# A change to a kernel

A Trainium2 kernel in raw Bass. Each change is traced through the code before it is run; then its result is given, and at the end why.

## The inputs

The reference program's inputs, by name, type and shape:

~~~text
x: float32 [16, 64, 256]
ctx_1024: float32 [16, 1601, 256]
L0_xattn_Wq: float32 [256, 256]
L0_xattn_bq: float32 [256]
L0_xattn_Wk: float32 [256, 256]
L0_xattn_bk: float32 [256]
L0_xattn_Wv: float32 [256, 256]
L0_xattn_bv: float32 [256]
L0_xattn_Wo: float32 [256, 256]
L0_xattn_bo: float32 [256]
L0_xattn_w1: float32 [64, 3]
L0_xattn_b1: float32 [64]
L0_xattn_w2: float32 [64, 64]
L0_xattn_b2: float32 [64]
L0_xattn_w3: float32 [1, 64]
L0_xattn_b3: float32 [1]
L0_attn_ln_g: float32 [256]
L0_attn_ln_b: float32 [256]
L0_attn_mix_w: float32 [256, 1, 3]
L0_attn_mix_b: float32 [256]
L0_attn_Wi: float32 [256, 256]
L0_attn_bi: float32 [256]
L0_attn_Wsin: float32 [256, 64]
L0_attn_bsin: float32 [64]
L0_attn_Wd: float32 [256, 64]
L0_attn_bd: float32 [64]
L0_attn_Wsel: float32 [256, 64]
L0_attn_bsel: float32 [64]
L0_attn_Wso: float32 [64, 256]
L0_attn_bso: float32 [256]
L0_attn_Wg: float32 [256, 256]
L0_attn_bg: float32 [256]
L0_attn_Wout: float32 [256, 256]
L0_attn_bout: float32 [256]
L0_ffn_w_gate: float32 [704, 256]
L0_ffn_w_up: float32 [704, 256]
L0_ffn_w_down: float32 [256, 704]
~~~

## The kernel

This version passes the check below. Parts that the changes do not touch are left out, as marked.

~~~python
from contextlib import ExitStack
import concourse.bass as bass
from concourse import mybir
ALU = mybir.AluOpType
ACT = mybir.ActivationFunctionType
AX = mybir.AxisListType
F32 = mybir.dt.float32
F32R = mybir.dt.float32r
I32 = mybir.dt.int32
P = 128
B = 16
SQ = 64
D = 256
DB = D // P
NTOK = B * SQ
TILES = NTOK // P
H = 16
HD = D // H
SK = 1601
NPAIR = H // 2
PPB = NPAIR // DB
QT4 = H // 4
TW = 4 * SQ
CH = [(0, 400), (400, 400), (800, 400), (1200, 401)]
NCH = len(CH)
CW = max(w for _, w in CH)
KTILES = (SK + P - 1) // P
KLAST = SK - (KTILES - 1) * P
GW = H // DB * SQ
S1U = NCH * NPAIR
S2U = KTILES * DB
VU = (KTILES + 1) // 2
DH = 64
SD = 64
FF = 704
FT = (FF + P - 1) // P
FLAST = FF - (FT - 1) * P
FC = FF // 2
QB = 16
EPS = 1e-5
NPR = 3
NKF = 2
LOG_T_MAX = 2.302585092994046
LOG_T_MIN = -LOG_T_MAX
STEPS = S1U
SQ_ACT = [u for u in range(S1U) if u % 4 == 3 or 1 <= u < 12]
SQ_DVE = [u for u in range(S1U) if u not in SQ_ACT]
HALF = P // 2
def before(u):
    return (u - 3, 0) if u >= 3 else ((S1U - 3, S1U - 2, S1U - 1)[(u + 1) % 3], 1)
PJ_PLAN = [(0, ("k", 4, 0)), (2, ("v", 4, 0)), (4, ("m", 0)), (6, ("m", 1)), (7, ("m", 2)), (8, ("k", 5, 0)),
           (10, ("v", 5, 0)), (12, ("k", 6, 0)), (14, ("v", 6, 0)), (16, ("k", 0, 1)), (18, ("v", 0, 1)),
           (20, ("k", 1, 1)), (22, ("v", 1, 1)), (24, ("k", 2, 1)), (26, ("v", 2, 1)), (28, ("k", 3, 1)),
           (30, ("v", 3, 1))]
N_M = sum(w[0] == "m" for _, w in PJ_PLAN)
N_OLD = sum(w[0] != "m" and w[-1] == 0 for _, w in PJ_PLAN)
N_NEW = len(PJ_PLAN) - N_M - N_OLD
CTX_AT = {3: (5, 0), 9: (6, 0), 13: (0, 1), 17: (1, 1), 21: (2, 1), 25: (3, 1), 29: (4, 1)}
UNTIL = [(lo + w - 1) // (2 * P) for lo, w in CH]
Q_AT = 12
MASK_AT = [13, 15]
Q_AT0, MASK_AT0 = 23, [25, 26]
S2_AT = [13 + v * 25 // (S2U - 1) for v in range(S2U)]
STATS_AT = [1, 3, 8, 9, 10]
W_AT, C_AT, GELU_AT = 2, 9, 5
DEN_AT = 9
FIN_AT = [10, 11]
Q2_AT = [10, 11]
COL = {}
for _n, _w in [("bq", 2), ("bk", 2), ("bv", 2), ("b1", 1), ("b2", 1), ("b3", 1), ("ln_g", 2), ("ln_b", 2),
               ("mix_w", 6), ("mix_b", 2), ("bi", 2), ("bsin", 1), ("bd", 1), ("bsel", 1), ("bso", 2), ("bg", 2)]:
    COL[_n] = sum(w for _, w in COL.values()), _w
NCOL = sum(w for _, w in COL.values())
CST = {"half": (0, 2), "par": (2, 2), "head": (4, QT4 * H)}
NCST = 4 + QT4 * H
QN = 10
WQ_CALLS = 6
WT_USES = 9
TL_USES = 15
NCONST, NLATE = 12, 8
SC_DIFF, SC_VAR, SC_CLIP, SC_Q2S, SC_N = 2, 11, 12, 17, 20
KS_N = 5
FIN_PV, FIN_N = 4, 7
SETUP_HALVES = 5
SETUP_MV = SETUP_LN = SETUP_HALVES + 2 * TILES
WQ_SLOT = {0: {2: 0, 8: 1, 14: 2, 20: 3}, 1: {10: 4, 16: 5}}
W_SLOT = {1: {8: 0, 11: 1, 14: 2, 17: 3, 20: 4, 23: 5}, 2: {8: 6, 11: 7, 14: 8}}
T_AT = {"wo": 12, "h_t": 18, "state": 21, "u": 23, "g": 25, "y": 27, "out": 29, "x_t": 36, "gate0": 38, "up0": 41,
        "gate1": 43, "up1": 46, "h_t0": 54, "h_t1": 56, "down": 58}
LN_AT = [14, 16, 31]
QUANT_AT = {LN_AT[2] + 1: (0, range(0, 5)), LN_AT[2] + 2: (0, range(5, 10)),
            **{T_AT["up1"] + 2 + i: (1, range(2 * i, 2 * i + 2)) for i in range(5)}}
TD_STEPS = ["x1a", "x1", "bn2", "ag2", "xin", "bn3", "base", "ag3", "h0", "c1g0", "c1g1", "c2g0", "c2g1", "c3g0",
            "c3g1", "dec", "dec2", "drive", "selh", "zero", "scan", "ss", "gg", "y0", "y1", "zm", "zt", "x2a", "x2",
            "bn4", "ag4", "xn4", "gate0", "up0", "gate1", "up1", "outs"]
TD = {n: i for i, n in enumerate(TD_STEPS)}
TD_N = len(TD_STEPS)
TA_STEPS = ["ht0", "ht1", "xst", "dec", "sel", "u0", "u1", "g0", "g1", "xq", "th0", "th1", "hq0", "hq1"]
TA = {n: i for i, n in enumerate(TA_STEPS)}
TA_N = len(TA_STEPS)
class Slot:
    def __init__(self, it, r, b=None):
        self.it, self.r, self.b = it, r, b
        self.first = 1 if b is None else 0
        self.par = r % 2
        self.tail = b is None or b >= 3
    def lin(self, k, c=0):
        return self.it * (2 * k) + (2 * k * self.first + k * self.r + c)
    def tile(self, k, c=0):
        return self.it * k + (c - k + k * self.first)
    def prev(self):
        if self.b is None:
            return Slot(self.it, self.r - 1)
        return Slot((self.b - 2) // 2, 1 + (self.b - 2) % 2, self.b - 1)
    def unit(self, step, lag):
        return (self, step - lag) if step >= lag else (self.prev(), STEPS + step - lag)
    def second(self, step, lag):
        at, s = (step - lag, self)
        if at < S2_AT[0]:
            at, s = STEPS + at, self.prev()
        return s, (S2_AT.index(at) if at in S2_AT else S2U)
    def td(self, name):
        return self.tile(TD_N, 1 if name is None else TD[name] + 2)
    def ta(self, name):
        return self.tile(TA_N, TA[name] + 1)
    def tl(self, use):
        return self.tile(TL_USES, use + 1)
    def qc(self, call):
        return self.tile(2 * QN, QN * (WQ_CALLS + call + 1))
    def q32(self, off):
        return self.it * 32 + 32 * ((self.r + off) // 2 + 1 + self.first)
    def loads(self, w, off):
        return self.it * (16 * VU) + 16 * (VU * self.first + (VU * (self.r + off) + w) // 2 + 1)
    def place(self, w, off):
        return (self.par + off + w) % NKF
    def q_at(self):
        return Q_AT0 if self.b == -1 else Q_AT
    def mask_at(self):
        return MASK_AT0 if self.b == -1 else MASK_AT
    def has(self, lo, hi):
        return self.b is None or lo <= self.b <= hi
    def pj(self, n):
        if self.b is None:
            return self.lin(N_M + N_OLD + N_NEW, N_NEW + N_OLD + N_NEW - (N_M + N_OLD + N_NEW) + n)
        full = N_M + N_OLD + N_NEW
        if self.b == -1:
            return n
        if self.b == 0:
            return N_NEW + n
        if self.b <= B - 1:
            return N_NEW + N_OLD + N_NEW + full * (self.b - 1) + n
        return N_NEW + N_OLD + N_NEW + full * (B - 2) + N_M + N_OLD + n
    def after(self, what):
        return next(use + 1 for _, use, w in self.plan() if w == what)
    def plan(self):
        got = []
        for step, what in PJ_PLAN:
            if what[0] == "m":
                ok = self.has(1, B)
            elif what[-1] == 0:
                ok = self.has(0, B - 1)
            else:
                ok = self.has(-1, B - 2)
            if ok:
                got.append((step, self.pj(len(got)), what))
        return got
def need(eng, sem, value):
    if isinstance(value, int) and value <= 0:
        return
    eng.wait_ge(sem, value)
def run(eng, slot):
    for b in (-1, 0, 1, 2):
        slot(Slot((b - 1) // 2, 1 + (b - 1) % 2, b))
    with eng.Fori(0, B // 2 - 2) as it:
        slot(Slot(it, 1))
        slot(Slot(it, 2))
    for b in range(B - 1, B + 3):
        slot(Slot((b - 1) // 2, 1 + (b - 1) % 2, b))
def build(nc, t, q_dram, out):
    ctx = ExitStack()
    with ctx:
        def sb(name, shape, dt=F32):
            return ctx.enter_context(nc.sbuf_tensor(name, shape, dt))
        def ps(name):
            return ctx.enter_context(nc.psum_tensor(name, [P, 512], F32))
        def sem(name):
            return ctx.enter_context(nc.semaphore(name))
# ... lines 188 to 192 left out
        wo = sb("wo", [P, DB, D])
        wkv = sb("wkv", [P, 2, 2, DB, D], F32R)
# ... lines 195 to 209 left out
        stage = sb("stage", [P, NKF, DB, 2 * P])
        cr = sb("cr", [P, NKF, 2, DB, 2 * P], F32R)
# ... lines 212 to 248 left out
        def part(n):
            taken[0] += n
            return late[:, taken[0] - n:taken[0]]
# ... lines 252 to 272 left out
        ctx_hi, ctx_lo = sem("ctx_hi"), sem("ctx_lo")
# ... lines 274 to 279 left out
        setup = sem("setup")
# ... lines 281 to 298 left out
        def col(name, k=0, n=P):
            return cols[0:n, COL[name][0] + k:COL[name][0] + k + 1]
        def cs(name, k=0):
            return cst[:, CST[name][0] + k:CST[name][0] + k + 1]
        block = ctx.enter_context(nc.Block())
        def span(start, size):
            return slice(start, start + size) if isinstance(start, int) else bass.ds(start, size)
        @block.sync
        def _(sp):
            def rowblocks(name):
                return t[name].rearrange("(c p) n -> p c n", p=P)
            sp.dma_start(xs[:, :, :], rowblocks("x")).then_inc(consts_in, 16)
            for w, n in ((wq, "wq"), (wk, "wk"), (wv, "wv"), (wo, "wo")):
                sp.dma_start(w[:, :, :], rowblocks(n)).then_inc(consts_in, 16)
            for w, n in ((ident, "ident"), (blockmask, "blockmask"), (cst, "cst"), (cols, "cols"),
                         (w2s, "w2"), (w3b, "w3b")):
                sp.dma_start(w[:, :], t[n]).then_inc(consts_in, 16)
            sp.dma_start(w1b[:, :, :], t["w1b"]).then_inc(consts_in, 16)
            def load_context(w, place, batch):
                lo = 2 * P * w
                n = min(2 * P, SK - lo)
                sp.dma_start(stage[:, place, :, 0:n], t["ctx"][batch, :, lo:lo + n]
                             .rearrange("a (c p) k -> p (a c) k", p=P)).then_inc(ctx_in[place], 16)
            for w in range(NKF):
                load_context(w, w, slice(0, 1))
# ... lines 324 to 326 left out
            def load_queries(par, start):
                for i in range(2):
                    sp.dma_start(qst[par][HALF * i:HALF * i + HALF, :, :],
                                 q_dram[:, span(start, SQ)].rearrange("(t p) n -> p t n", p=HALF)
                                 ).then_inc(q_in[par], 16)
            load_queries(0, 0)
            for w, n in ((gate_raw, "gate"), (up_raw, "up"), (down_raw, "down"), (wi, "wi"), (wg2, "wg2"),
                         (wout, "wout")):
                sp.dma_start(w[:, :, :], rowblocks(n)).then_inc(late_in, 16)
            sp.dma_start(wso[:, :], t["wso"]).then_inc(late_in, 16)
            sp.dma_start(wst[:, :, :, :].rearrange("p a c n -> p (a c) n"), rowblocks("wst")).then_inc(late_in, 16)
            def slot(s):
                if s.tail and s.r == 1:
                    need(sp, wt_out, WT_USES)
                    need(sp, td, s.td(None))
                    sp.dma_start(xt[:, :], t["x"][span(s.tile(P), P), :]).then_inc(xt_in, 16)
                for w in range(VU):
                    if s.b is None or -1 <= s.b <= B - 2:
# ... lines 345 to 348 left out
                        if s.b != -1 or w >= NKF:
                            need(sp, ctx_lo, s.lin(VU, VU + w - 1))
                            load_context(w, s.place(w, 1), span(s.lin(1, 1), 1))
                    if w == VU - 2 and s.tail and s.r == 2:
                        need(sp, td, s.td("outs"))
                        sp.dma_start(out[span(s.tile(P), P), :], outs[:, :]).then_inc(out_done, 16)
                if s.b == 2:
                    sp.wait_ge(wt_out, WT_USES)
                    sp.dma_start(rows[:, :, :], t["rows"]).then_inc(out_done, 16)
            run(sp, slot)
            sp.wait_ge(out_done, 16 * TILES + 16)
        @block.tensor
        def _(pe):
            pe.wait_ge(consts_in, 16 * NCONST)
            banks = [s1p[0], s1p[1], s1p[2], s2p[0]]
            for k in range(4):
                g, half = k % 2, k // 2
                pe.wait_ge(setup, SETUP_LN + 4 * (half + 1))
                for j in range(4):
                    mm = nc.tensor.transpose(banks[k][:, P * j:P * j + P], xn[:, 4 * half + j, P * g:P * g + P],
                                             ident[:, :])
                mm.then_inc(setup_pe, 1)
            for k in range(4):
                g, half = k % 2, k // 2
                pe.wait_ge(setup_act, 4)
                for d in range(DB):
                    mm = nc.tensor.matmul(banks[k][:, :], wq[:, d, P * g:P * g + P],
                                          xnt[:, d, 512 * half:512 * half + 512], start=(d == 0), stop=(d == DB - 1))
                mm.then_inc(setup_pe, 1)
            pe.wait_ge(setup_act, 8)
            def project(s, use, what):
                need(pe, pj_free, use)
                if what[0] == "m":
                    n = what[1]
                    if n == 0:
                        need(pe, sc, s.lin(SC_N, SC_VAR - SC_N))
                        for i in range(2):
                            for f in range(3):
                                mm = nc.tensor.matmul(pjp[0:DH, NPAIR * i:NPAIR * i + NPAIR], w1m[:, f, i, :],
                                                      feat[1 - s.par][:, f, :], start=(f == 0), stop=(f == 2))
                    elif n == 1:
                        mm = nc.tensor.matmul(pjp[:, 0:H], w2s[:, :], hid[:, 0, :], start=True, stop=True)
                    else:
                        mm = nc.tensor.matmul(pjp[:, 0:H], w3b[:, :], hid[:, 1, :], start=True, stop=True)
                else:
                    _, w, off = what
                    need(pe, ctx_lo, s.lin(VU, VU * off + w + 1))
                    parts = [(0, 0, 0), (0, 0, 1), (0, 1, 0), (0, 1, 1), (1, 0, 0), (1, 0, 1)]
                    c = cr[:, s.place(w, off), :, :, :]
                    if what[0] == "k":
                        n = 2 * P if w < VU - 1 else KLAST + KLAST % 2
                        for g in range(DB):
                            for cp, wp, d in parts:
                                mm = nc.tensor.matmul(pjp[:, 2 * P * g:2 * P * g + n], wkv[:, 0, wp, d, P * g:P * g + P],
                                                      c[:, cp, d, 0:n], start=(cp + wp + d == 0),
                                                      stop=((cp, d) == (1, 1)))
                    else:
                        for j in range(min(2, KTILES - 2 * w)):
                            m = P if 2 * w + j < KTILES - 1 else KLAST
                            for cp, wp, d in parts:
                                mm = nc.tensor.matmul(pjp[0:m, D * j:D * j + D], c[:, cp, d, P * j:P * j + m],
                                                      wkv[:, 1, wp, d, :], start=(cp + wp + d == 0),
                                                      stop=((cp, d) == (1, 1)))
                mm.then_inc(pj_full, 1)
            def scores(s, u):
# ... lines 414 to 418 left out
                if p == 0:
                    for done in (k_hi, k_lo, k_lo2):
                        need(pe, done, s.lin(VU, UNTIL[c] + 1))
                if u == (NCH - 1) * NPAIR:
                    need(pe, ks_ready, s.lin(KS_N, KS_N))
# ... lines 424 to 447 left out
            def probs(g, k):
                return acc[:, g, :] if k == 0 else pring[:, (DB * k + g - DB) % NPR, :]
# ... lines 450 to 462 left out
            def denominators(s):
                need(pe, p_added, s.lin(S2U - DB, -(S2U - DB)))
                for j in range(PPB):
                    for g in range(DB):
                        mm = nc.tensor.matmul(pvp[32 * j:32 * j + 32, 2 * P + P * g:2 * P + P * g + P], ones[:, :],
                                              acc[:, g, P * j:P * j + P], start=False, stop=True,
                                              skip_group_check=True)
                mm.then_inc(den_done, 1)
            def weights(use):
                if use == 0:
                    pe.wait_ge(late_in, 16 * NLATE)
                if use < 6:
                    raw = (gate_raw, up_raw)[use // 3]
                    pe.wait_ge(qc, QN * (2 * (use // 3) + (1 if use % 3 == 0 else 2)))
                    need(pe, wt_out, use)
                    k = use % 3
                    for d in range(DB):
                        for j in range(2):
                            mm = nc.tensor.transpose(tlp[:, 2 * P * d + P * j:2 * P * d + P * j + P],
                                                     raw[:, 2 * k + j, P * d:P * d + P], ident[:, :])
                else:
                    pe.wait_ge(qc, QN * 6)
                    need(pe, wt_out, use)
                    k = use - 6
                    for j in range(2):
                        m = min(P, FF - P * (2 * k + j))
                        for d in range(DB):
                            mm = nc.tensor.transpose(tlp[0:m, D * j + P * d:D * j + P * d + P],
                                                     down_raw[:, d, P * (2 * k + j):P * (2 * k + j) + m], ident[:, :])
                mm.then_inc(wt_full, 1)
            def tail(s, pos):
                def blocks(w, rhs, bias_free):
                    for g in range(DB):
                        for d in range(DB):
                            last = nc.tensor.matmul(tlp[:, P * g:P * g + P], w[:, d, P * g:P * g + P], rhs[:, d, :],
                                                    start=(d == 0), stop=(d == DB - 1))
                    return last
# ... lines 500 to 595 left out
        def _(act):
            banks = [s1p[0], s1p[1], s1p[2], s2p[0]]
            for k in range(4):
                g, half = k % 2, k // 2
                act.wait_ge(setup_pe, k + 1)
                nc.scalar.activation(xnt[:, g, 512 * half:512 * half + 512], banks[k][:, :],
                                     ACT.Identity).then_inc(setup_act, 1)
            act.wait_ge(setup, SETUP_HALVES)
            for k in range(4):
                g, half = k % 2, k // 2
# ... lines 606 to 608 left out
            def project(s, use, what):
                if what[0] == "v" or what == ("m", 2):
                    return
                need(act, pj_full, use + 1)
                if what[0] == "m":
                    n = what[1]
                    nc.scalar.activation(hid[:, n, :], pjp[0:DH, 0:H], ACT.Gelu,
                                         bias=col("b1" if n == 0 else "b2", 0, DH)).then_inc(pj_free, 1)
                    return
                _, w, off = what
                m = 2 * P if w < VU - 1 else KLAST
                if w == 0:
                    need(act, ks_ready, s.lin(KS_N, KS_N))
                for done in (k_lo, k_lo2):
                    need(act, done, s.lin(VU, VU * off + w + 1 - NKF))
                for g in range(DB):
                    mm = nc.scalar.activation(kf[:, s.place(w, off), g, 0:m], pjp[:, 2 * P * g:2 * P * g + m],
                                              ACT.Identity, bias=col("bk", g), accum_out=ksum[:, g, w:w + 1])
                mm.then_inc(pj_free, 1)
            def split_context(s, w, off):
                need(act, ctx_in[s.place(w, off)], s.loads(w, off))
                if w < NKF:
                    need(act, pj_full, s.after(("v", VU + w - NKF, 0)) if s.has(0, B) else 0)
                elif ("v", w - NKF, off) in [what for _, _, what in s.plan()]:
                    need(act, pj_full, s.after(("v", w - NKF, off)))
                else:
                    need(act, pj_full, s.prev().after(("v", w - NKF, 1)))
                nc.scalar.activation(cr[:, s.place(w, off), 0, :, :], stage[:, s.place(w, off), :, :],
                                     ACT.Identity).then_inc(ctx_hi, 1)
            def exp1(s, u):
                c, p = u // NPAIR, u % NPAIR
                w = CH[c][1]
                need(act, s1_max, s.lin(S1U, u + 1))
                was, back = before(u)
                if was in SQ_DVE:
                    need(act, s1_sq, s.lin(len(SQ_DVE), SQ_DVE.index(was) + 1 - len(SQ_DVE) * back))
                else:
                    need(act, s1_sqa, s.lin(len(SQ_ACT), SQ_ACT.index(was) + 1 - len(SQ_ACT) * back))
                nc.scalar.activation(ering[:, u % 3, 0:w], s1p[u % 3][:, 0:w], ACT.Exp,
                                     bias=negm[s.par][:, p, c:c + 1],
                                     accum_out=s1c[s.par][:, p, c:c + 1]).then_inc(s1_exp, 1)
            def squares(s, u):
                c, p = u // NPAIR, u % NPAIR
                e = ering[:, u % 3, 0:CH[c][1]]
                need(act, s1_exp, s.lin(S1U, u + 1))
                nc.scalar.activation(e, e, ACT.Square, accum_out=s2c[s.par][:, p, c:c + 1]).then_inc(s1_sqa, 1)
            def exp2(s, v):
                k, g = v // DB, v % DB
                m = P if k < KTILES - 1 else KLAST
                need(act, s2_full, s.lin(S2U, v + 1 - S2U))
                if k == 0:
                    need(act, den_done, s.lin(1, -1))
                    dst = acc[:, g, :]
                else:
                    need(act, p_added, s.lin(S2U - DB, v - DB - NPR + 1 - (S2U - DB)))
                    need(act, pv_done, s.lin(S2U, (v - NPR if v - NPR >= DB else v - NPR - DB) + 1 - S2U))
                    dst = pring[0:m, (v - DB) % NPR, :]
                nc.scalar.activation(dst, s2p[v % 2][0:m, :], ACT.Exp).then_inc(s2_exp, 1)
            def weights(use):
                act.wait_ge(wt_full, use + 1)
                if use < 6:
                    dst = (gate_t, up_t)[use // 3]
                    lo = 2 * P * (use % 3)
                    w = min(2 * P, FF - lo)
                    nc.scalar.activation(dst[:, :, lo:lo + w],
                                         tlp[:, :].rearrange("p (d n) -> p d n", d=DB)[:, :, 0:w],
                                         ACT.Identity).then_inc(wt_out, 1)
                elif use < 8:
                    k = 2 * (use - 6)
                    nc.scalar.activation(down_t[:, k:k + 2, :].rearrange("p a b -> p (a b)"), tlp[:, :],
                                         ACT.Identity).then_inc(wt_out, 1)
                else:
                    nc.scalar.activation(down_t[:, 4, :], tlp[:, 0:D], ACT.Identity)
                    nc.scalar.activation(down_t[0:FLAST, 5, :], tlp[0:FLAST, D:2 * D],
                                         ACT.Identity).then_inc(wt_out, 1)
            def tail(s, pos):
# ... lines 685 to 714 left out
                elif pos == T_AT["h_t0"] + 1:
                    need(act, tl_full, s.tl(12))
                    nc.scalar.activation(hqt[:, 0:4, :].rearrange("p a b -> p (a b)"), tlp[:, :],
                                         ACT.Identity).then_inc(ta, 1)
                elif pos == T_AT["h_t1"] + 1:
                    need(act, tl_full, s.tl(13))
                    nc.scalar.activation(hqt[:, 4, :], tlp[:, 0:P], ACT.Identity)
                    nc.scalar.activation(hqt[0:FLAST, 5, :], tlp[0:FLAST, P:2 * P], ACT.Identity).then_inc(ta, 1)
            def slot(s):
                plan = {step: (use, what) for step, use, what in s.plan()}
                for step in range(STEPS):
# ... lines 726 to 740 left out
                    if s_.has(0, B - 1) and u in SQ_ACT:
                        squares(s_, u)
                    s_, at = s.unit(step, 1)
                    uses = {step_: (use, what) for step_, use, what in s_.plan() if what[0] == "k"}
                    if at in uses:
                        project(s_, *uses[at])
                    if step in CTX_AT and s.has(*((-1, B - 2) if CTX_AT[step][1] else (0, B - 1))):
                        split_context(s, *CTX_AT[step])
                    if s.b in W_SLOT and step - 1 in W_SLOT[s.b]:
                        weights(W_SLOT[s.b][step - 1])
# ... lines 751 to 754 left out
            run(act, slot)
        @block.gpsimd
        def _(pool):
            nc.gpsimd.memset(powh[:, :], -0.5)
            nc.gpsimd.memset(epst[:, :], EPS).then_inc(setup_pool, 1)
            pool.wait_ge(setup_pool, 1)
            pool.wait_ge(setup, SETUP_MV)
            nc.gpsimd.tensor_tensor(rstd[:, :], mv[:, :, 1], epst[:, :], ALU.add).then_inc(setup_pool, 1)
            pool.wait_ge(setup_pool, 2)
            nc.gpsimd.tensor_tensor(rstd[:, :], rstd[:, :], powh[:, :], ALU.pow).then_inc(setup_pool, 1)
            def slot(s):
                for step in range(STEPS):
                    if step == Q2_AT[0] and s.has(1, B):
                        need(pool, sc, s.lin(SC_N, 0))
                        need(pool, s2_full, s.lin(S2U, -S2U))
                        nc.gpsimd.tensor_tensor(shift[:, :, :], ident[:, :].unsqueeze(1).to_broadcast([P, NPAIR, P]),
                                                r8[:, 2, :].unsqueeze(2).to_broadcast([P, NPAIR, P]),
                                                ALU.mult).then_inc(q2_pool, 1)
                    if step == Q2_AT[1] and s.has(1, B):
                        nc.gpsimd.tensor_tensor(
                            q2bd[:, 1, :, :].rearrange("p t (h q) -> p t h q", h=4),
                            q_lo[:, :, :].bitcast(F32).unsqueeze(2).to_broadcast([P, QT4, 4, SQ]),
                            blockmask[:, :].unsqueeze(1).unsqueeze(3)
                            .to_broadcast([P, QT4, 4, SQ]), ALU.mult).then_inc(q2_pool, 1)
                    if step in s.mask_at() and s.has(-1, B - 2):
                        part = s.mask_at().index(step)
                        need(pool, s1_full, s.lin(S1U, 0))
                        need(pool, q_split, s.lin(2, 3 + part))
                        nc.gpsimd.tensor_tensor(
                            qbd[1 - s.par][:, part, :, :].rearrange("p t (h q) -> p t h q", h=4),
                            (q_hi, q_lo)[part][:, :, :].bitcast(F32).unsqueeze(2).to_broadcast([P, QT4, 4, SQ]),
                            blockmask[:, :].unsqueeze(1).unsqueeze(3)
                            .to_broadcast([P, QT4, 4, SQ]), ALU.mult).then_inc(qbd_ready, 1)
                    s_, v = s.second(step, 2)
                    if s_.has(1, B) and DB <= v < S2U:
                        k, g = v // DB, v % DB
                        m = P if k < KTILES - 1 else KLAST
                        need(pool, s2_exp, s_.lin(S2U, v + 1 - S2U))
                        if k == 1:
                            need(pool, pv_done, s_.lin(S2U, v - 1 - S2U))
                        else:
                            need(pool, p_added, s_.lin(S2U - DB, v - 3 - (S2U - DB)))
                        a = acc[0:m, g, :]
                        nc.gpsimd.tensor_tensor(a, a, pring[0:m, (v - DB) % NPR, :], ALU.add).then_inc(p_added, 1)
                    s_, at = s.unit(step, 2)
                    for at_, use, what in s_.plan():
                        if at_ == at and what[0] == "k":
                            _, w, off = what
                            lo = 2 * P * w
                            m = min(2 * P, SK - lo)
                            k = kst[(s_.par + off) % 2]
                            need(pool, k_hi, s_.lin(VU, VU * off + w + 1))
                            if s.tail and s.r == 1:
                                need(pool, tg, s.tile(6, 2 * sum(at < step for at in LN_AT)))
                            if s.has(1, B):
                                need(pool, q2_pool, s.lin(2, sum(at <= step for at in Q2_AT) - 2))
                            if s.has(-1, B - 2):
                                need(pool, qbd_ready, s.lin(2, 2 + sum(at <= step for at in s.mask_at())))
                            if s.has(1, B):
                                n1, n2 = (sum(at + 2 <= k for at in S2_AT[DB:]) for k in (step, STEPS + step))
                                need(pool, p_added, s.lin(S2U - DB, n1 + n2 - 2 * (S2U - DB)))
                            nc.gpsimd.tensor_tensor(k[HALF:P, 0::2, lo:lo + m],
                                                    kf[0:HALF, s_.place(w, off), :, 0:m],
                                                    k[0:HALF, 0::2, lo:lo + m].bitcast(F32),
                                                    ALU.subtract).then_inc(k_lo, 1)
                            need(pool, k_lo, s_.lin(VU, VU * off + w + 1))
                    pos = step + STEPS * (s.r - 1)
                    if s.tail and pos in LN_AT:
                        n = LN_AT.index(pos)
                        need(pool, td, s.td(("ag2", "ag3", "ag4")[n]))
                        nc.gpsimd.tensor_tensor(rstd[:, n:n + 1], mv[:, n, 1:2], epst[:, 0:1],
                                                ALU.add).then_inc(tg, 1)
                        need(pool, tg, s.tile(6, 2 * n + 1))
                        nc.gpsimd.tensor_tensor(rstd[:, n:n + 1], rstd[:, n:n + 1], powh[:, 0:1],
                                                ALU.pow).then_inc(tg, 1)
            run(pool, slot)
        @block.vector
        def _(dve):
            class Chain:
                def __init__(self, sem_, base):
                    self.sem, self.base, self.n = sem_, base, 0
                def __call__(self, ins, wait=True):
                    ins.then_inc(self.sem, 1)
                    self.n += 1
                    if wait:
                        dve.wait_ge(self.sem, self.base + self.n)
            c = Chain(setup, 0)
            nc.vector.memset(idle[:, :], 0.0).then_inc(td, 1)
            c(nc.vector.memset(ones[:, :], 1.0), False)
            dve.wait_ge(consts_in, 16 * NCONST)
            c(nc.vector.tensor_scalar(ones_r[:, :], ident[:, :], 0.0, 1.0, ALU.mult, ALU.add), False)
# ... lines 846 to 848 left out
            assert c.n == SETUP_HALVES
            for tt in range(TILES):
                c(nc.vector.bn_stats(bns[:, tt, :], xs[:, tt, :]), False)
            dve.wait_ge(setup, c.n)
            for tt in range(TILES):
                c(nc.vector.bn_aggr(mv[:, tt, :], bns[:, tt, :]), False)
            assert c.n == SETUP_MV
            dve.wait_ge(setup, c.n)
            dve.wait_ge(setup_pool, 3)
            assert c.n == SETUP_LN
            for tt in range(TILES):
                c(nc.vector.tensor_scalar(xn[:, tt, :], xs[:, tt, :], mv[:, tt, 0:1], rstd[:, tt:tt + 1], ALU.subtract,
                                          ALU.mult), False)
            for i, w in enumerate((wk, wv)):
                c(nc.vector.tensor_copy(wkv[:, i, 0, :, :], w[:, :, :]))
                c(nc.vector.tensor_tensor(wkv[:, i, 1, :, :], w[:, :, :], wkv[:, i, 0, :, :].bitcast(F32),
                                          ALU.subtract), False)
            for f, k in enumerate((1.0 / (SQ * SK), -1.0 / SQ, 1.0 / SQ)):
                for i in range(2):
                    c(nc.vector.tensor_scalar(w1m[:, f, i, :], w1b[:, f, :], cst[:, i:i + 1], k, ALU.mult, ALU.mult),
                      False)
            dve.wait_ge(setup, c.n)
            def quantize(v, nb, idx, ops=range(QN)):
                n = nb * QB
# ... lines 873 to 875 left out
                def wide(x):
                    return x.unsqueeze(2).to_broadcast([P, nb, QB])
                for op in ops:
                    if op > 0:
                        dve.wait_ge(qc, idx + op)
                    if op == 0:
                        ins = nc.vector.tensor_reduce(am, v, AX.X, ALU.max, apply_absolute_value=True)
                    elif op == 1:
                        ins = nc.vector.tensor_scalar(scale, am, 1.0 / 6.0, 1e-12, ALU.mult, ALU.max)
                    elif op == 2:
                        ins = nc.vector.reciprocal(inv, scale)
# ... lines 887 to 893 left out
                    elif op == 6:
                        ins = nc.vector.tensor_scalar(m, m, 1.0, 1.5 * 2.0 ** 22, ALU.max, ALU.mult)
                    elif op == 7:
                        ins = nc.vector.tensor_tensor(qa[:, 0:n], qa[:, 0:n], m, ALU.add)
                    elif op == 8:
                        ins = nc.vector.tensor_tensor(qa[:, 0:n], qa[:, 0:n], m, ALU.subtract)
                    else:
                        ins = nc.vector.tensor_tensor(v, a, wide(scale), ALU.mult)
                    ins.then_inc(qc, 1)
            def blocks16(v):
                return v.rearrange("p (a b) -> p a b", b=QB)
            def weights(call):
                if call == 0:
                    dve.wait_ge(late_in, 16 * NLATE)
                else:
                    dve.wait_ge(qc, QN * call)
                if call < 4:
                    raw = (gate_raw, up_raw)[call // 2]
                    k = 3 * (call % 2)
                    v = raw[:, k:k + 3, :].rearrange("p a b -> p (a b)")
                else:
                    v = down_raw[:, call - 4, :]
                quantize(blocks16(v), v.shape[1] // QB, QN * call)
            def split_queries(s):
                need(dve, q_in[1 - s.par], s.q32(1))
                need(dve, qbd_ready, s.lin(2, 2))
                if s.has(1, B):
                    need(dve, q2_pool, s.lin(2, 0))
                q = Chain(q_split, s.lin(2, 2))
                q(nc.vector.tensor_copy(q_hi[:, :, :], qst[1 - s.par][:, :, :]))
                q(nc.vector.tensor_tensor(q_lo[:, :, :], qst[1 - s.par][:, :, :], q_hi[:, :, :].bitcast(F32),
                                          ALU.subtract), False)
            def maxima(s, u):
                ch, p = u // NPAIR, u % NPAIR
                w = CH[ch][1]
                need(dve, s1_full, s.lin(S1U, u + 1))
                if ch == NCH - 1:
                    nc.vector.tensor_copy(feat[s.par][:, 0, p:p + 1], s1p[u % 3][:, w:w + 1])
                nc.vector.tensor_reduce(negm[s.par][:, p, ch:ch + 1], s1p[u % 3][:, 0:w], AX.X, ALU.max,
                                        negate=True).then_inc(s1_max, 1)
            def squares(s, u):
                ch, p = u // NPAIR, u % NPAIR
                e = ering[:, u % 3, 0:CH[ch][1]]
                need(dve, s1_exp, s.lin(S1U, u + 1))
                nc.vector.tensor_tensor_reduce(e, e, e, 1.0, 0.0, ALU.mult, ALU.add,
                                               s2c[s.par][:, p, ch:ch + 1]).then_inc(s1_sq, 1)
# ... lines 940 to 942 left out
                def wide(x):
                    return x.unsqueeze(2).to_broadcast([P, NPAIR, NCH])
# ... lines 945 to 1001 left out
            def project(s, use, what):
                if what[0] == "v":
                    _, w, off = what
                    need(dve, pj_full, use + 1)
                    dst = vt[(s.par + off) % 2]
                    if w < VU - 1:
                        nc.vector.tensor_copy(dst[:, 2 * w:2 * w + 2, :].rearrange("p a b -> p (a b)"),
                                              pjp[:, :]).then_inc(pj_free, 1)
                    else:
                        nc.vector.tensor_copy(dst[0:KLAST, KTILES - 1, :], pjp[0:KLAST, 0:D]).then_inc(pj_free, 1)
                elif what[0] == "k":
                    _, w, off = what
                    lo = 2 * P * w
                    m = min(2 * P, SK - lo)
                    k = kst[(s.par + off) % 2]
                    f = kf[:, s.place(w, off), :, 0:m]
                    need(dve, pj_free, use + 1)
                    for i in range(2):
                        half = slice(HALF * i, HALF * i + HALF)
                        last = nc.vector.tensor_copy(k[half, i::2, lo:lo + m], f[half, :, :])
                    last.then_inc(k_hi, 1)
                    need(dve, k_hi, s.lin(VU, VU * off + w + 1))
                    nc.vector.tensor_tensor(k[0:HALF, 1::2, lo:lo + m], f[HALF:P, :, :],
                                            k[HALF:P, 1::2, lo:lo + m].bitcast(F32),
                                            ALU.subtract).then_inc(k_lo2, 1)
                    if w == VU - 1:
                        c = Chain(ks_ready, s.lin(KS_N, 0))
                        c(nc.vector.tensor_reduce(ksf[:, :], ksum[:, :, :], AX.X, ALU.add))
                        for i in range(2):
                            half = slice(HALF * i, HALF * i + HALF)
                            c(nc.vector.tensor_copy(k[half, i::2, SK], ksf[half, :]), i == 1)
                        for i in range(2):
                            half = slice(HALF * i, HALF * i + HALF)
                            other = slice(HALF * (1 - i), HALF * (1 - i) + HALF)
                            c(nc.vector.tensor_tensor(k[other, i::2, SK], ksf[half, :],
                                                      k[half, i::2, SK].bitcast(F32), ALU.subtract), False)
                        assert c.n == KS_N
            def finish(s, part):
                if part == 1:
                    return divide(s)
                c = Chain(fin_c, s.lin(FIN_N, -2 * FIN_N))
                pv = pvp[:, 0:2 * P].rearrange("p (g i q) -> p g i q", g=DB, i=2)
                dn = pvp[:, 2 * P:4 * P].rearrange("p (g i q) -> p g i q", g=DB, i=2)
                need(dve, den_done, s.lin(1, -1))
                c(nc.vector.tensor_scalar(fin[:, 0, :, :], dn[:, :, 0, :], cst[:, 2:3], None, ALU.mult), False)
                c(nc.vector.tensor_scalar(fin[:, 1, :, :], pv[:, :, 0, :], cst[:, 2:3], None, ALU.mult))
                c(nc.vector.scalar_tensor_tensor(out=fin[:, 0, :, :], in0=dn[:, :, 1, :], scalar=cst[:, 3:4],
                                                 in1=fin[:, 0, :, :], op0=ALU.mult, op1=ALU.add), False)
                c(nc.vector.scalar_tensor_tensor(out=fin[:, 1, :, :], in0=pv[:, :, 1, :], scalar=cst[:, 3:4],
                                                 in1=fin[:, 1, :, :], op0=ALU.mult, op1=ALU.add))
                assert c.n == FIN_PV
            def divide(s):
                c = Chain(fin_c, s.lin(FIN_N, FIN_PV - 2 * FIN_N))
                c(nc.vector.reciprocal(fin[:, 0, :, :], fin[:, 0, :, :]))
                c(nc.vector.tensor_tensor(fin[:, 1, :, :], fin[:, 1, :, :], fin[:, 0, :, :], ALU.mult))
                bv = cols[:, COL["bv"][0]:COL["bv"][0] + DB].unsqueeze(2).to_broadcast([P, DB, SQ])
                c(nc.vector.tensor_tensor(attnt[:, :, SQ * s.par:SQ * s.par + SQ], fin[:, 1, :, :], bv, ALU.add), False)
                assert FIN_PV + c.n == FIN_N
            def tail(s, pos):
                def chain(first):
                    return Chain(td, s.tile(TD_N, TD[first] + 1))
                if pos == T_AT["wo"] + 1:
                    need(dve, tl_full, s.tl(0))
                    need(dve, xt_in, s.tile(16, 16))
                    need(dve, out_done, s.tile(16, 16))
# ... lines 1067 to 1072 left out
                elif pos == LN_AT[0] + 1:
                    need(dve, tg, s.tile(6, 2))
# ... lines 1075 to 1080 left out
                elif pos == LN_AT[1] + 1:
                    need(dve, tg, s.tile(6, 4))
# ... lines 1083 to 1086 left out
                elif pos == T_AT["h_t"] + 2:
# ... lines 1088 to 1090 left out
                    for k, tap in enumerate((1, 0, 2)):
                        for g in range(DB):
# ... lines 1093 to 1097 left out
                            else:
                                if g == 0:
                                    dve.wait_ge(td, c.base + c.n)
                                c(nc.vector.scalar_tensor_tensor(out=dst, in0=src, scalar=w, in1=dst, op0=ALU.mult,
                                                                 op1=ALU.add), False)
                elif pos == T_AT["state"] + 2:
                    need(dve, ta, s.ta("sel"))
                    c = chain("dec")
# ... lines 1106 to 1117 left out
                elif pos == T_AT["y"] + 1:
# ... lines 1119 to 1121 left out
                    for g in range(DB):
                        c(nc.vector.scalar_tensor_tensor(out=zt[:, g, :], in0=tlp[:, P * g:P * g + P],
                                                         scalar=col("bso", g), in1=ut[:, g, :], op0=ALU.add,
                                                         op1=ALU.subtract), g == DB - 1)
                    c(nc.vector.tensor_tensor(zt[:, :, :], zt[:, :, :], gt[:, :, :], ALU.mult))
                    c(nc.vector.tensor_tensor(zt[:, :, :], zt[:, :, :], ut[:, :, :], ALU.add), False)
# ... lines 1128 to 1135 left out
                elif pos == LN_AT[2] + 1:
                    need(dve, tg, s.tile(6, 6))
                    need(dve, td, s.td("ag4"))
                    c = chain("xn4")
                    c(nc.vector.tensor_scalar(xn4[:, :], x2[:, :], mv[:, 2, 0:1], rstd[:, 2:3], ALU.subtract, ALU.mult))
                elif pos in (T_AT["gate0"] + 2, T_AT["gate1"] + 2):
                    k = 0 if pos == T_AT["gate0"] + 2 else 1
                    need(dve, ta, s.ta(("th0", "th1")[k]))
                    c = chain(("gate0", "gate1")[k])
                    c(nc.vector.scalar_tensor_tensor(out=hb[:, FC * k:FC * k + FC], in0=th[:, :], scalar=1.0,
                                                     in1=tlp[:, 0:FC], op0=ALU.add, op1=ALU.mult))
                elif pos in (T_AT["up0"] + 1, T_AT["up1"] + 1):
                    k = 0 if pos == T_AT["up0"] + 1 else 1
                    need(dve, tl_full, s.tl(9 + 2 * k))
                    c = chain(("up0", "up1")[k])
                    h_ = hb[:, FC * k:FC * k + FC]
                    c(nc.vector.scalar_tensor_tensor(out=h_, in0=h_, scalar=0.5, in1=tlp[:, 0:FC], op0=ALU.mult,
                                                     op1=ALU.mult))
                elif pos == T_AT["down"] + 1:
                    need(dve, tl_full, s.tl(14))
                    c = chain("outs")
                    c(nc.vector.tensor_tensor(outs[:, :], tlp[:, 0:D], x2[:, :], ALU.add), False)
                if pos in QUANT_AT:
                    call, ops = QUANT_AT[pos]
                    v = (xn4, hb)[call]
                    if ops[0] == 0:
                        need(dve, td, s.td(("xn4", "up1")[call]))
                    quantize(blocks16(v[:, :]), v.shape[1] // QB, s.tile(2 * QN, QN * (WQ_CALLS + call)), ops)
            def slot(s):
                for step in range(STEPS):
                    s_, at = s.unit(step, 1)
                    for at_, use, what in s_.plan():
                        if at_ == at and what[0] == "v":
                            project(s_, use, what)
                    if s.has(0, B - 1):
                        maxima(s, step)
                    s_, u = s.unit(step, 2)
                    if s_.has(0, B - 1) and u in SQ_DVE:
                        squares(s_, u)
                    s_, at = s.unit(step, 2)
                    for at_, use, what in s_.plan():
                        if at_ == at and what[0] == "k":
                            project(s_, use, what)
                    if s.has(1, B) and step in STATS_AT:
                        statistics(s, STATS_AT.index(step))
                    if s.has(2, B + 1) and step in FIN_AT:
                        finish(s, FIN_AT.index(step))
                    if step == s.q_at() and s.has(-1, B - 2):
                        split_queries(s)
                    if step - 1 in CTX_AT and s.has(*((-1, B - 2) if CTX_AT[step - 1][1] else (0, B - 1))):
                        w, off = CTX_AT[step - 1]
                        need(dve, ctx_hi, s.lin(VU, VU * off + w + 1))
                        c = cr[:, s.place(w, off), :, :, :]
                        nc.vector.tensor_tensor(c[:, 1, :, :], stage[:, s.place(w, off), :, :],
                                                c[:, 0, :, :].bitcast(F32), ALU.subtract).then_inc(ctx_lo, 1)
                    if s.b in WQ_SLOT and step in WQ_SLOT[s.b]:
                        weights(WQ_SLOT[s.b][step])
                    if s.tail:
                        tail(s, step + STEPS * (s.r - 1))
                if s.b == 2:
                    dve.wait_ge(wt_out, WT_USES)
                    nc.vector.memset(ht[:, :, :, :], 0.0).then_inc(ht_zero, 1)
                    dve.wait_ge(ht_zero, 1)
            run(dve, slot)
def kernel(**inputs):
    import numpy as np
    import concourse.bacc as bacc
    from concourse.bass_utils import run_bass_kernel_spmd
    arrays = layout(inputs, np)
    nc = bacc.Bacc("TRN2", target_bir_lowering=False, num_devices=1)
    t = {n: nc.dram_tensor(f"in_{n}", a.shape, mybir.dt.from_np(a.dtype), kind="ExternalInput").ap()
         for n, a in arrays.items()}
    q_dram = nc.dram_tensor("q_dram", (D, NTOK), F32, kind="Internal").ap()
    out = nc.dram_tensor("out_y", (NTOK, D), F32, kind="ExternalOutput").ap()
    build(nc, t, q_dram, out)
    r = run_bass_kernel_spmd(nc, [{f"in_{n}": a for n, a in arrays.items()}], core_ids=[0])
    return r.results[0]["out_y"].reshape(B, SQ, D)
def layout(inputs, np):
    v = {n: np.asarray(a) for n, a in inputs.items()}
    x_, a_ = "L0_xattn_", "L0_attn_"
    def c(a):
        return np.ascontiguousarray(a)
    def column(a):
        a = a.reshape(-1)
        if a.size == 1:
            return np.broadcast_to(a.reshape(1, 1), (P, 1))
        if a.size < P:
            return np.concatenate([a, np.zeros(P - a.size, a.dtype)]).reshape(P, 1)
        return a.reshape(-1, P).T
# ... lines 1225 to 1236 left out
    return {
        "x": c(v["x"].reshape(NTOK, D)),
        "ctx": c(v["ctx_1024"].transpose(0, 2, 1)),
        "wq": c(v[x_ + "Wq"].T), "wk": c(v[x_ + "Wk"].T), "wv": c(v[x_ + "Wv"].T), "wo": c(v[x_ + "Wo"].T),
        "w1b": c(np.broadcast_to(v[x_ + "w1"].T, (P, 3, DH))),
        "w2": c(np.concatenate([v[x_ + "w2"].T, np.zeros((DH, P - DH), np.float32)], axis=1)),
# ... lines 1243 to 1247 left out
        "up": c(np.concatenate([v["L0_ffn_w_up"], np.zeros((FT * P - FF, D), np.float32)])),
        "down": c(v["L0_ffn_w_down"]),
        "cols": c(np.concatenate([mix if n == "mix_w" else column(v[vec[n]]) for n in COL], axis=1)),
        "ident": np.eye(P, dtype=np.float32),
# ... lines 1252 to 1255 left out
~~~

## The check

Each version is built for the chip and then run in the instruction-level simulator with its race detector on. The run must end, and the outputs must be finite and agree with the reference within bounds. A version can fail by a data race, a semaphore race, a deadlock, NaN or inf, wrong values, a read of memory that it has not written, or a refusal by the build. The simulator fills memory that was never written with NaN and refuses most reads of bytes that still belong to an earlier tile. The race detector takes semaphore waits and drains, with what follows from them, as order. Queue order serves between TensorE's matmuls and transposes, except in the row-tile case below; on another engine it does not order a compute instruction's write after an earlier compute instruction's read, whatever the distance. It also counts as data races, when nothing orders them, two engines on one PSUM bank and 32-partition quadrant, reads included; two matmuls from different row tiles of one tiling mode into one bank and quadrant; and two Pool instructions in which different Q7 cores both read or both write the same 16 partitions, the cores being counted from each operand's start partition. A wait on an engine's compute instruction covers its earlier compute instructions. Most reads of SBUF or PSUM bytes last written under another tensor's name are refused, padding included.

## Change 1, to the kernel above

~~~diff
--- before.py
+++ after.py
@@ -55,7 +55,7 @@
 N_M = sum(w[0] == "m" for _, w in PJ_PLAN)
 N_OLD = sum(w[0] != "m" and w[-1] == 0 for _, w in PJ_PLAN)
 N_NEW = len(PJ_PLAN) - N_M - N_OLD
-CTX_AT = {3: (5, 0), 9: (6, 0), 13: (0, 1), 17: (1, 1), 21: (2, 1), 25: (3, 1), 29: (4, 1)}
+CTX_AT = {3: (5, 0), 4: (6, 0), 13: (0, 1), 17: (1, 1), 21: (2, 1), 25: (3, 1), 29: (4, 1)}
 UNTIL = [(lo + w - 1) // (2 * P) for lo, w in CH]
 Q_AT = 12
 MASK_AT = [13, 15]
@@ -64,7 +64,7 @@
 STATS_AT = [1, 3, 8, 9, 10]
 W_AT, C_AT, GELU_AT = 2, 9, 5
 DEN_AT = 9
-FIN_AT = [10, 11]
+FIN_AT = [11, 12]
 Q2_AT = [10, 11]
 COL = {}
 for _n, _w in [("bq", 2), ("bk", 2), ("bv", 2), ("b1", 1), ("b2", 1), ("b3", 1), ("ln_g", 2), ("ln_b", 2),
@@ -85,9 +85,9 @@
 SETUP_MV = SETUP_LN = SETUP_HALVES + 2 * TILES
 WQ_SLOT = {0: {2: 0, 8: 1, 14: 2, 20: 3}, 1: {10: 4, 16: 5}}
 W_SLOT = {1: {8: 0, 11: 1, 14: 2, 17: 3, 20: 4, 23: 5}, 2: {8: 6, 11: 7, 14: 8}}
-T_AT = {"wo": 12, "h_t": 18, "state": 21, "u": 23, "g": 25, "y": 27, "out": 29, "x_t": 36, "gate0": 38, "up0": 41,
-        "gate1": 43, "up1": 46, "h_t0": 54, "h_t1": 56, "down": 58}
-LN_AT = [14, 16, 31]
+T_AT = {"wo": 13, "h_t": 19, "state": 22, "u": 24, "g": 26, "y": 28, "out": 30, "x_t": 37, "gate0": 39, "up0": 42,
+        "gate1": 44, "up1": 47, "h_t0": 55, "h_t1": 57, "down": 59}
+LN_AT = [15, 17, 32]
 QUANT_AT = {LN_AT[2] + 1: (0, range(0, 5)), LN_AT[2] + 2: (0, range(5, 10)),
             **{T_AT["up1"] + 2 + i: (1, range(2 * i, 2 * i + 2)) for i in range(5)}}
 TD_STEPS = ["x1a", "x1", "bn2", "ag2", "xin", "bn3", "base", "ag3", "h0", "c1g0", "c1g1", "c2g0", "c2g1", "c3g0",
@@ -376,6 +376,7 @@
                                           xnt[:, d, 512 * half:512 * half + 512], start=(d == 0), stop=(d == DB - 1))
                 mm.then_inc(setup_pe, 1)
             pe.wait_ge(setup_act, 8)
+            pe.wait_ge(setup, SETUP_LN + TILES + 4)
             def project(s, use, what):
                 need(pe, pj_free, use)
                 if what[0] == "m":
@@ -804,6 +805,9 @@
                             m = min(2 * P, SK - lo)
                             k = kst[(s_.par + off) % 2]
                             need(pool, k_hi, s_.lin(VU, VU * off + w + 1))
+                            n1 = [VU * off + w + 1 for at, (w, off) in CTX_AT.items()
+                                  if at + 1 < step and s.has(-1, B - 2 if off else B - 1)]
+                            need(pool, ctx_lo, s.lin(VU, max(n1, default=5)))
                             if s.tail and s.r == 1:
                                 need(pool, tg, s.tile(6, 2 * sum(at < step for at in LN_AT)))
                             if s.has(1, B):
@@ -818,6 +822,12 @@
                                                     k[0:HALF, 0::2, lo:lo + m].bitcast(F32),
                                                     ALU.subtract).then_inc(k_lo, 1)
                             need(pool, k_lo, s_.lin(VU, VU * off + w + 1))
+                    if step - 1 in CTX_AT and s.has(*((-1, B - 2) if CTX_AT[step - 1][1] else (0, B - 1))):
+                        w, off = CTX_AT[step - 1]
+                        need(pool, ctx_hi, s.lin(VU, VU * off + w + 1))
+                        c = cr[:, s.place(w, off), :, :, :]
+                        nc.gpsimd.tensor_tensor(c[:, 1, :, :], stage[:, s.place(w, off), :, :],
+                                                c[:, 0, :, :].bitcast(F32), ALU.subtract).then_inc(ctx_lo, 1)
                     pos = step + STEPS * (s.r - 1)
                     if s.tail and pos in LN_AT:
                         n = LN_AT.index(pos)
@@ -1182,12 +1192,6 @@
                         finish(s, FIN_AT.index(step))
                     if step == s.q_at() and s.has(-1, B - 2):
                         split_queries(s)
-                    if step - 1 in CTX_AT and s.has(*((-1, B - 2) if CTX_AT[step - 1][1] else (0, B - 1))):
-                        w, off = CTX_AT[step - 1]
-                        need(dve, ctx_hi, s.lin(VU, VU * off + w + 1))
-                        c = cr[:, s.place(w, off), :, :, :]
-                        nc.vector.tensor_tensor(c[:, 1, :, :], stage[:, s.place(w, off), :, :],
-                                                c[:, 0, :, :].bitcast(F32), ALU.subtract).then_inc(ctx_lo, 1)
                     if s.b in WQ_SLOT and step in WQ_SLOT[s.b]:
                         weights(WQ_SLOT[s.b][step])
                     if s.tail:
~~~

### Trace

1. Hunks in order.
   - `CTX_AT`: the split of context window (6,0) goes from step 9 to step 4. Touches `cr`, `stage`, `ctx_hi`, `ctx_lo`.
   - `FIN_AT` goes from [10, 11] to [11, 12]. Touches `fin`, `pvp`, `attnt`, `fin_c`.
   - `T_AT` and `LN_AT` all rise by one. Touches `tlp`, `td`, `ta`, `tg`, and through them `QUANT_AT`.
   - PE gains a wait on `setup`.
   - Pool's K subtract gains a wait on `ctx_lo`.
   - Pool gains the low-part context subtract, incrementing `ctx_lo`; DVE loses it together with its `ctx_hi` wait.

2. Window (6,0) at step 4. ACT first waits `ctx_in`, then `("v", 4, 0)` is in the plan, so it waits `s.after(("v", 4, 0))`. PE issues that at plan step 2, after K(4,0) at step 0 is evacuated by ACT at step 1. Both are before ACT's step 4. Windows 4 and 6 share a place: (par+4)%2 equals (par+6)%2. PE's V(4) is the last reader of that place, and its K(4) came before. The overwrite is closed by that `pj_full` wait.
   Can the load be late enough to cycle? In the slot before, SP loads w=6 after `ctx_lo` reaches `s.lin(VU, VU + 5)`, that is, after split (4,1), which Pool does at step 30. In a tail slot with r=2 it also first waits for `outs`, now at pos 60, step 28. Neither depends on the next slot. No cycle there. The dict order 3, 4, 13, ... still yields counts 6, 7, 8, ..., so the `ctx_hi` numbering stands.

3. Finish. `divide` now writes `attnt` at step 12 and "wo" is at 13; before it was 11 and 12. `finish` waits `den_done`, with `DEN_AT` = 9 on PE. The bodies of `values` and the PE tail are left out, so their waits on `fin_c` cannot be read; the printed order keeps the same distance to "wo", and part 0 at step 11 is still ahead of the first second-pass step, 13.

4. Tail shift. The largest position is down+1 = 60, below 64. QUANT entries become 33, 34 and 49..53, in r=2. One item crosses the slot border: LN_AT[2] moves from 31 (r=1, step 31) to 32 (r=2, step 0). `tile` uses only `it` and `first`; b=3 and b=4 both have it=1, so `tg` values agree across the border. DVE consumes it at pos 33 with `tile(6, 6)`, and Pool waits `ag4`, which belongs to the group after "out" at 30. The order on `td` is kept, since every entry moves alike.

5. Does the Pool K subtract at step 2 of r=2 still stand ordered after the `rstd` pair at step 0? Its cores are skewed: it writes from partition 64 and reads `kf` from 0. The `tg` wait is only for `s.r == 1`. The `p_added` wait decides: at step 2, S2_AT is 13+v, so n1=0 and n2 counts `at` from 15 to 32, 18 in all. Pool's add at step 2 has v=19, the 18th, and is issued ahead of the K subtract and after the `rstd` pair. Waiting on it covers the pair. In r=1 at step 18 the sum over 15 and 17 gives 4, which are both issued. Good for both parities.

6. PE wait. `SETUP_LN + TILES + 4`: after `SETUP_LN` come TILES writes of `xn`, then two instructions for each of `wk` and `wv`. The count is exactly the last `wkv` write, and six `w1m` increments follow, so it is reached. This replaces the order that PE formerly had through DVE's `ctx_lo`. `w1m` is covered by the `sc` wait from b=1. DVE's setup needs only `setup_pool` and the DMA, so no cycle.

7. The new `ctx_lo` wait on Pool. The Trainium skill's GPSIMD page says successive Pool instructions are no barrier between Q7 cores, and the check counts as a race two unordered Pool instructions in which different Q7 cores both write the same 16 partitions, so each split must be complete before the skewed subtract. With VU=7, K subtracts fall at steps 2, 10, 14, 18, 22, 26, 30.
   - Step 2: no `at+1 < 2`, default 5: the five splits of off=1 in the slot before, `lin(7, 5)`. b=0: 5, with 5 made in b=-1.
   - Step 10: at=3 and 4 gives 7. Splits were issued at steps 4 and 5.
   - Step 14: 13+1 < 14 is false, 7; split (0,1) follows the subtract in the same step.
   - Step 18: 8. Step 30: at=25 gives 11; (4,1) follows.
   - b=-1: subtracts begin at step 18 with 8−7=1, and one split is made; the off=0 entries wrongly admitted there never are the maximum.
   - b=15: only steps 2, 10, 14, values 5, 7, 7. At b=16 no K exists, so the default is never asked for.
   The comprehension's `at`, `w`, `off` are local, and `n1` is reassigned later. Every count is of splits already issued, neither one short nor one unreachable.

8. After each K subtract Pool waits `k_lo`, so the following split, with full 128 partitions from 0, is clear of the skew. Against the other Pool work (mask, `shift`, adds, `rstd`) it is aligned core by core.

9. Split operands. SBUF only, as GPSIMD requires; output F32R, as `q2bd` and `kst` already are from Pool. `ctx_hi` orders ACT's write of part 0 and, through ACT's `ctx_in` wait, the stage DMA. Part 1's old PE readers are behind ACT's `pj_full` wait. PE's next reads wait `ctx_lo`; ACT's next overwrite of part 0 waits PE, which waited Pool. SP's reload waits `ctx_lo`, which carries ACT's read too. `ctx_lo` now has a single incrementing engine.

10. Deadlock by steps. Pool's split at step t needs ACT t−1. PE's K(5,0), K(6,0), K(0,1) at 8, 12, 16 need Pool steps 4, 5, 14; K(1,1), K(2,1), K(3,1) at 20, 24, 28 need 18, 22, 26; the next slot's K(4,0) at step 0 needs 30. Among Pool's blockers ahead of step 14 are `q2` (DVE step 9), the mask (DVE step 12) and `k_hi` of K(6,0) (DVE 14, ACT 13, PE 12, Pool 5). All run backwards in time.

11. What DVE lost. The `ctx_hi` wait also covered ACT's earlier work. DVE's printed consumers have their own: `squares` waits `s1_exp`, K waits `pj_free` for `kf` and `ksum`, the printed tail steps that read `sel` or `th` wait `ta`. The `statistics` body is left out, so its wait for ACT's `s2c` cannot be checked.

12. Weighing. No fault follows from the printed lines. The riskiest access is the Pool subtract into `c[:, 1]` beside the skewed K subtract; `need(pool, ctx_lo, s.lin(VU, max(n1, default=5)))` before and the `k_lo` wait after close it. The residue is an unseen reader that leaned on DVE's old `ctx_hi` wait. The forecast is a pass.

Verdict before the run: it passes the check (chance of passing: 82 in 100).

### Result

The version passed the check.

## Why change 1 passed

A near version failed with a data race:

~~~text
RaceCondition: Single-core race (core 0)
READ(wkv) without proper synchronization with prior op WRITE(wkv) which is DVE instruction #31, but this READ is only synchronized with DVE instructions through #30.
Prior Instruction I-8318 : DVE TensorCopy out=[dt.float32r@wkv_set:[[2048, 128], [1, 512]]] in=[dt.float32@pring_set:[[1536, 128], [1, 512]]]  update:S[setup]++1
Current Instruction I-353 :  PE Matmult wait:S[ctx_lo]>=1 out=[dt.float32@pjp_set:[[512, 128], [1, 256]]] in=[dt.float32r@cr_set:[[2048, 128], [1, 256]], dt.float32r@wkv_set:[[2048, 128], [1, 128]]] start_tensor_calc=True stop_tensor_calc=False tile_size=(128, 128) tile_position=(0, 0) 
~~~

From that version to this one:

~~~diff
--- before.py
+++ after.py
@@ -377,4 +377,5 @@
                 mm.then_inc(setup_pe, 1)
             pe.wait_ge(setup_act, 8)
+            pe.wait_ge(setup, SETUP_LN + TILES + 4)
             def project(s, use, what):
                 need(pe, pj_free, use)
~~~

The place most easily broken is PE's first K projection. In the kernel before the change DVE wrote `wkv` during setup and later made the context subtract that increments `ctx_lo`. PE's `need(pe, ctx_lo, ...)` therefore covered the earlier DVE writes, by the check's rule that "A wait on an engine's compute instruction covers its earlier compute instructions".

With the subtract moved to Pool, the first `ctx_lo` increment carries no DVE history for `wkv`: the printed Pool setup waits only for `SETUP_MV`, which is 21, and ACT, whose `ctx_hi` the split waits for, has by then waited for none of DVE's `wkv` writes, directly or through PE's `setup_pe`. PE's own last `setup` wait is `SETUP_LN + 4 * (half + 1)`, at most 21 + 8 = 29, the last `xn` write.

The near version's message shows this gap. The matmul with `wait:S[ctx_lo]>=1` reads `wkv`, while DVE #31, a TensorCopy updating `setup`, is unordered; PE is synchronized only through #30. Counting the `idle` memset as #1, #30 is the `xn` write at `setup` 29 and #31 the copy of `wk`.

The added `pe.wait_ge(setup, SETUP_LN + TILES + 4)` asks for 21 + 8 + 4 = 33: eight `xn` writes, then two instructions for each of `wk` and `wv`. That covers every `wkv` write, and the six `w1m` increments follow, so it is reachable. The rule is the check's, and the message agrees with it.

On a chip. No chip run of this version is shown, and a pass in the simulator leaves that open.

The trace in hindsight. The forecast was right. Step 6 decided it: it counted the wait to the last `wkv` write and named the lost order through DVE's `ctx_lo`, which the near version's message bears out. One detail of step 4 is false: `run` puts b=3 and b=4 in the `Fori` loop with `it` 0, not 1; they still share one `it`, so the step's conclusion stands. Step 12 ranked the Pool subtract beside the skewed K subtract above the `wkv` order; no run shown tests removal of the waits that close it (not run). Step 3 on `fin_c`, step 6 on the `sc` cover for `w1m`, and step 11 on `s2c` rested on left-out lines. The pass settles for the simulator that no unseen reader needed DVE's old `ctx_hi` wait.

To carry over. When the instruction that increments a semaphore moves to another engine, list every earlier read and write of the old engine, and of the engines it had waited for, that waiters on that semaphore were also ordered behind, one-time setup writes included, and find the wait or drain that now covers each.
